# A change to a kernel

A Trainium2 kernel in Tile for eight cores. Each change is traced through the code before it is run; then its result is given, and at the end why.

## The inputs

From the reference program:

~~~python
kernel_name = 'mk_prb_d1_jaxref_r8_a74348'
~~~

The reference program's inputs, by name, type and shape, before any split over the cores:

~~~text
L0_attn_x: bfloat16 [8, 512, 128]
L0_attn_Wqkv: bfloat16 [384, 128]
L0_attn_bqkv: bfloat16 [384]
L0_attn_Wo: bfloat16 [128, 128]
L0_attn_bo: bfloat16 [128]
L0_ffn_Wqkv: bfloat16 [6, 128, 3072]
L0_ffn_q_scale: bfloat16 [6, 64]
L0_ffn_k_scale: bfloat16 [6, 64]
L0_ffn_Wo: bfloat16 [6, 1024, 128]
L0_ffn_ln_g: bfloat16 [6, 128]
L0_ffn_ln_b: bfloat16 [6, 128]
L0_ffn_W1: bfloat16 [6, 128, 682]
L0_ffn_b1: bfloat16 [6, 682]
L0_ffn_W2: bfloat16 [6, 341, 128]
L0_ffn_b2: bfloat16 [6, 128]
~~~

## The kernel

This version passes the check below. Parts that the changes do not touch are left out, as marked.

~~~python
import math
import numpy as np
import concourse.bass as bass
import concourse.tile as tile
from concourse import mybir
BF = mybir.dt.bfloat16
F32 = mybir.dt.float32
A = mybir.AluOpType
AF = mybir.ActivationFunctionType
NPBF = mybir.dt.np(BF)
# ... lines 11 to 16 stand in the diff
    half = np.arange(0, DH, 2, dtype=np.float64)
    inv_freq = 1.0 / 10000.0 ** (half / DH)
    t = np.arange(S, dtype=np.float64)
    fr = t[:, None] * inv_freq[None, :]
    base = (half + 0.4 * DH) / (1.4 * DH)
    sc = base[None, :] ** ((t[:, None] - S // 2) / 16.0)
    cos, sin = np.cos(fr).T, np.sin(fr).T
# ... lines 24 to 27 left out
def _masks():
    p = np.arange(128)[:, None]
    i = np.arange(64)[None, :]
    m0 = np.where((p >= i) & (p <= i + 32), 0.0, -1e30)
    m1 = np.where((p >= i + 32) & (p <= i + 64), 0.0, -1e30)
    mf = np.where(p >= 32, m0, -1e30)
    full = np.broadcast_to(np.stack([m0, m1], 1)[:, None], (128, 4, 2, 64))
# ... lines 35 to 48 stand in the diff
            t = max(t, d.end + self.SYNC)
        if op.alloc:
            pool, n = op.alloc
            fr = sorted(self.slots[pool])
            if len(fr) < n:
                return None
            t = max(t, fr[n - 1] + self.SYNC)
        return t
    def emit(self, op):
        t = self.start(op)
        if op.alloc:
            pool, n = op.alloc
            self.slots[pool] = sorted(self.slots[pool])[n:]
        self.eng[op.eng] = t + op.cost
        op.end = t + op.cost + op.lat
        for d in op.free:
            pool, n = d.alloc
            self.slots[pool] += [op.end] * n
def kernel(tc, ins, outs):
    nc = tc.nc
    out = outs[0]
    PS = bass.MemoryType.PSUM
    tabD = nc.inline_tensor(_tables(), name="rot_tables")
    maskD = nc.inline_tensor(_masks(), name="band_masks")
    identD = nc.inline_tensor(np.eye(128).astype(NPBF), name="ident_bf")
# ... lines 74 to 80 left out
    for hg in range(4):
# ... lines 82 to 85 left out
    for hg in range(4):
        oh[:, hg, hg::4] = 1.0
    ohD = nc.inline_tensor(oh.astype(NPBF), name="onehot_head")
    import contextlib
    st = contextlib.ExitStack()
    with st:
        cst = st.enter_context(tc.tile_pool(name="cst", bufs=1))
        wp = st.enter_context(tc.tile_pool(name="wp", bufs=2))
# ... lines 94 to 101 stand in the diff
        def act(*a, **k):
            return nc.scalar.activation(*a, **k)
        def after(later, earlier):
            tc.add_manual_dep(later.ins, earlier.ins.name,
                              mybir.DependencyInfo(mybir.DependencyClass.NoSync, mybir.DependencyReason.DATA), reason="order")
        drp = st.enter_context(tc.tile_pool(name="drp", bufs=2, space=bass.MemoryType.DRAM))
# ... lines 108 to 155 stand in the diff
        nc.sync.dma_start(bct[:], bcD[:, :, :])
        oht = cst.tile([128, 4, 32], BF, name="oht")
# ... lines 158 to 163 stand in the diff
        nc.vector.memset(eps[:], 1e-5)
# ... lines 165 to 196 stand in the diff
            nc.vector.bn_stats(stt[:, c, :], xf[:, c, :])
            nc.vector.bn_aggr(mv[:, c, :], stt[:, c, :])
# ... lines 199 to 216 stand in the diff
            nc.tensor.transpose(pv_[:, i, 0:6], vp[:, i, :], ident[0:6, 0:6])
        vec = cst.tile([128, 13, 6], F32, name="vec")
        nc.vector.tensor_copy(vec[:], pv_[:, :, 0:6])
        lnb = cst.tile([128, 6], BF, name="lnb")
        nc.vector.tensor_copy(lnb[:], vec[:, 5, :])
        rt, w1g, b1p = [], [], []
        def prep_layer(l):
# ... lines 224 to 234 left out
            for m, (o, n) in enumerate(MB):
                nc.tensor.matmul(pb[0:n, m:m + 1], lhsT=w1[l][:, o:o + n], rhs=lnb[:, l:l + 1], start=True, stop=True)
                nc.tensor.matmul(pb[0:n, 3 + m:4 + m], lhsT=w1[l][:, NI + o:NI + o + n], rhs=lnb[:, l:l + 1], start=True, stop=True)
            t = wp.tile([128, 6], F32, name="b1p_", tag="b1p")
            for m, (o, n) in enumerate(MB):
                nc.vector.tensor_tensor(t[0:n, m:6:3], pb[0:n, m:6:3], vec[0:n, 7 + m:13:3, l], A.add)
            b1p.append(t)
        K = [kp.tile([128, 2, 4, 32 + S], BF, name="K", tag="K") for i in range(2)]
# ... lines 243 to 253 stand in the diff
                small_ = small[:, hf, :]
                def table(k):
                    return rt[l][:, k:k + 2, lo:lo + HT].unsqueeze(2).to_broadcast([128, 2, 4, HT])
                raw, rb, m2t = {}, {}, {}
                evs = {0: [], 1: []}
                def project(kind, j):
                    if j == 0:
                        raw[kind] = sb.tile([128, 2, 4, HT], BF, name="raw", tag=T("raw"), bufs=2)
                    for half in range(2):
                        p = Op("PE", 0.43, dx0, alloc=("gen", 1))
                        yield p
                        ps = gen.tile([128, 2, HT], F32, name="psqk", tag="gen")
# ... lines 266 to 272 left out
                def square(kind, j, out):
# ... lines 274 to 279 left out
                    for half in range(2):
                        for i in range(2):
                            hg = 2 * j + i
                            nc.tensor.matmul(small_[32 * hg:32 * hg + 32], lhsT=e4t[:], rhs=sq[:, half, i, :],
                                             start=(half == 0), stop=(half == 1), tile_position=(0, 32 * hg), skip_group_check=True)
                    out.append(n)
                def norm(kind, deps, out):
                    o1 = Op("DVE", 0.33, deps)
# ... lines 288 to 294 stand in the diff
                    act(rc[:], n2s[:], AF.Exp, scale=-0.5)
                    out += [o2, rc]
                def spread(kind, o2, rc, out):
                    rb[kind] = sb.tile([128, 4, HT], BF, name="rb", tag=T("rb"), bufs=2)
# ... lines 299 to 348 left out
                vns, vss, vd = [], [], []
                for cc in range(HT // 128):
# ... lines 351 to 374 left out
                    vd.append(d)
                yield from rot_add(0, qa[:])
                yield from rot_norm(0, qa[:], rbq, Qd)
                pT = sb.tile([128, 2, 4, 4, 2, 64], BF, name="pT", tag=T("m2"), bufs=1)
                ex = []
                for cc in range(2):
# ... lines 381 to 391 stand in the diff
                        q = Op("PE", 0.95, Qd + Kd)
                        yield q
                        for hg in range(4):
                            for j in range(2):
                                k0 = 128 * c + 32 * j
                                q0 = 128 * cc + 64 * j
                                for half in range(2):
                                    for g in gs:
# ... lines 400 to 409 stand in the diff
                for hg in range(4):
                    for g in range(4):
# ... lines 412 to 423 stand in the diff
                nc.sync.dma_start(dd[:, :], dx[:])
                r = Op("SP", 1.1, [w], lat=2.0)
                yield r
                rd = sb.tile([128, 2, 4, HT], BF, name="rd", tag=T("qa"), bufs=1)
                for hh in range(2):
                    src = dd[64 * hh:64 * hh + 64, :].rearrange("(o q x) t -> o q (x t)", o=1, q=2)[:, :, 0:4 * HT]
                    nc.sync.dma_start(rd[64 * hh:64 * hh + 64].rearrange("p q a t -> p q (a t)"), src.to_broadcast([64, 2, 4 * HT]))
                att = sb.tile([128, 8, HT], BF, name="att", tag=T("raw"), bufs=2)
# ... lines 432 to 440 stand in the diff
                                for hh in range(2):
                                    pair = 2 * hg + q
                                    nc.tensor.matmul(po[64 * hh:64 * hh + 64, hg, q, :],
                                                     lhsT=vt[:, 128 * pair + 64 * hh:128 * pair + 64 * hh + 64],
                                                     rhs=pT[:, cc, 2 * q + hh, hg, j, :],
                                                     start=True, stop=True, tile_position=(0, 64 * hh), skip_group_check=True)
# ... lines 447 to 463 left out
                plo = Op("PE", 0.22, [x1], alloc=("gen", 1))
                yield plo
                pl = gen.tile([128, 2, HT], F32, name="pl", tag="gen")
                nc.tensor.matmul(pl[:, 0, :], lhsT=cen[:], rhs=xf_[:, lo:lo + HT], start=True, stop=True)
                o = Op("ACT", 0.27, [plo])
                yield o
                sq2 = sm.tile([128, HT], BF, name="sq2", tag=T("sq2"))
                act(sq2[:], pl[:, 0, :], AF.Square)
# ... lines 472 to 508 stand in the diff
                p2 = gen.tile([128, HT], F32, name="p2", tag="gen")
                for m, (o_, n) in enumerate(MB):
                    nc.tensor.matmul(p2[:], lhsT=w2[l][0:n, m, :], rhs=hT[0:n, m, :], start=(m == 0), stop=(m == 2))
                o = Op("DVE", 0.8, [p2o], free=[p2o])
                yield o
                nc.vector.scalar_tensor_tensor(Xa[:, lo:lo + HT], p2[:], vec[:, 6, l:l + 1], Xb[:, lo:lo + HT], A.add, A.add)
                if l < DEPTH - 1:
                    shift_copy(Xa, xs[0], lo, lo + HT)
                dx0 = [o]
        attnT = cst.tile([128, S], F32, name="attnT")
# ... lines 519 to 527 stand in the diff
            wqp = cst.tile([128, 2, 16, 32], BF, name="wqp")
            nc.gpsimd.memset(wqp[:], 0.0)
            yield Op("DVE", 0.4)
            for i in range(2):
                nc.vector.tensor_copy(wqp[:, i, :, 0:8], wT[:, :, 8 * i:8 * i + 8])
            xv = xnT[:].rearrange("p (a g t) -> p g a t", g=4, t=32)
# ... lines 534 to 542 stand in the diff
                                             start=True, stop=True, tile_position=(0, 32 * g), skip_group_check=True)
                    yield Op("DVE", 0.6, [p], free=[p])
                    nc.vector.tensor_tensor(qk[i][:, :, 4 * r8:4 * r8 + 4, :].rearrange("p a r t -> p r a t"),
                                            ps[:].rearrange("p r (a t) -> p r a t", t=32),
# ... lines 547 to 555 stand in the diff
                                     rhs=wT[:, rho:16:4, 16:24], start=True, stop=True, tile_position=(0, 32 * rho), skip_group_check=True)
            yield Op("DVE", 0.6, [p], free=[p])
            nc.vector.tensor_tensor(vm[:, :, :, 0:8], ps[:], bv[:].unsqueeze(1).to_broadcast([128, 16, 4, 8]), A.add)
            ones32 = cst.tile([128, 32], BF, name="ones32")
# ... lines 560 to 568 stand in the diff
                                         start=True, stop=True, tile_position=(0, 32 * g), skip_group_check=True)
                yield Op("DVE", 0.6, [p], free=[p])
                nc.vector.tensor_copy(woT[:, 4 * r4:4 * r4 + 4, :], pt[:])
            bof = cst.tile([128, 1], F32, name="bof")
# ... lines 573 to 579 stand in the diff
                    lastn = None
                    pend = []
                    def numden():
                        g, h, b2, e, pe = pend.pop(0)
                        n = Op("PE", 0.86, [e])
                        yield n
                        for j in range(2):
                            b = 2 * b2 + j
                            nc.tensor.matmul(nd[32 * g:32 * g + 32, 0, :], lhsT=vm[:, h, b, :], rhs=pe[:, j, :], start=(b == 0), stop=False,
                                             tile_position=(0, 32 * g), skip_group_check=True)
                            nc.tensor.matmul(nd[32 * g:32 * g + 32, 1, :], lhsT=ones32[:], rhs=pe[:, j, :], start=False, stop=(b == 3),
# ... lines 591 to 607 stand in the diff
                            pend.append((g, h, b2, e, pe))
                            if len(pend) > 1:
# ... lines 610 to 622 stand in the diff
                pg = pnd.tile([128, 4, 32], F32, name="pg", tag="nd")
                for r in range(16):
                    nc.tensor.matmul(pg[:], lhsT=woT[32 * g:32 * g + 32, r, :], rhs=vals[32 * g:32 * g + 32, :, r, :],
# ... lines 626 to 636 stand in the diff
                        yield Op("DVE", 0.54)
                        nc.vector.tensor_scalar(t[:, 4 * k + half, :], tabs[:, 2 * k, :], vec[:, 2 * k + half, l:l + 1], None, A.mult)
                        nc.vector.tensor_scalar(t[:, 4 * k + 2 + half, :], tabs[:, 2 * k + 1, :], vec[:, 2 * k + half, l:l + 1],
                                                -1.0 if half else 1.0, A.mult, A.mult)
                rt.append(t)
                yield Op("DVE", 0.31, [d])
                t = wp.tile([128, 682], BF, name="w1g_", tag="w1g")
                nc.vector.tensor_scalar(t[:], w1[l][:], vec[:, 4, l:l + 1], None, A.mult)
                w1g.append(t)
                p = Op("PE", 0.5, [d], alloc=("gen", 1))
                yield p
                pb = gen.tile([128, 6], F32, name="pb", tag="gen")
                for m, (o, n) in enumerate(MB):
                    nc.tensor.matmul(pb[0:n, m:m + 1], lhsT=w1[l][:, o:o + n], rhs=lnb[:, l:l + 1], start=True, stop=True)
                    nc.tensor.matmul(pb[0:n, 3 + m:4 + m], lhsT=w1[l][:, NI + o:NI + o + n], rhs=lnb[:, l:l + 1], start=True, stop=True)
                yield Op("DVE", 0.3, [p], free=[p])
                t = wp.tile([128, 6], F32, name="b1p_", tag="b1p")
                for m, (o, n) in enumerate(MB):
# ... lines 655 to 665 stand in the diff
        def allowed(k):
            n = cnt[k]
            if held[k]:
                return True
            bdone = "B" not in streams
            if k == "A":
                if n % NL == 0 and n > 0 and len(b1p) <= n // NL:
# ... lines 673 to 717 stand in the diff
~~~

## The check

Each version is built for the chip and then run in the instruction-level simulator with its race detector on. The run must end, and the outputs must be finite and agree with the reference within bounds. A version can fail by a data race, a semaphore race, a deadlock, NaN or inf, wrong values, a read of memory that it has not written, or a refusal by the build. The simulator fills memory that was never written with NaN and refuses most reads of bytes that still belong to an earlier tile. Tile gives a tile its slot at its first write; tiles of one tag take their slots in the order in which the code first writes them, while other ready work may be reordered; a deadlock over slots is found when the kernel is built.

## Change 1, to the kernel above

~~~diff
--- before.py
+++ after.py
@@ -11,6 +11,7 @@
 DEPTH, NH, DH, S, D, NI = 6, 16, 64, 512, 128, 341
 MB = [(0, 128), (128, 128), (256, 85)]
 HT = 256
+LOG_LIM = 43.0
 def input_shard_spec():
     return {"L0_attn_x": (("core_a", "core_b", "hbm"), None, None)}
 def _tables():
@@ -35,14 +36,20 @@
     first = np.broadcast_to(np.stack([mf, m1], 1)[:, None], (128, 4, 2, 64))
     return np.stack([full, first], 0).reshape(2, 128, 512).astype(NPBF)
 class Op:
-    def __init__(self, eng, cost, deps=(), alloc=None, free=(), lat=0.0):
-        self.eng, self.cost, self.deps, self.alloc, self.free, self.lat = eng, cost, deps, alloc, free, lat
+    def __init__(self, eng, cost, deps=(), alloc=None, free=(), lat=0.0, tbl=0):
+        cost *= 0.65 if eng == "PE" else 1.0
+        self.eng, self.cost, self.deps, self.alloc, self.free, self.lat, self.tbl = eng, cost, deps, alloc, free, lat, tbl
         self.end = 0.0
 class Merger:
     SYNC = 0.15
     def __init__(self, caps):
         self.eng = {}
         self.slots = {k: [0.0] * n for k, n in caps.items()}
+    def ready(self, op):
+        t = self.eng.get(op.eng, 0.0)
+        for d in op.deps:
+            t = max(t, d.end + self.SYNC)
+        return t
     def start(self, op):
         t = self.eng.get(op.eng, 0.0)
         for d in op.deps:
@@ -94,8 +101,7 @@
         kp = st.enter_context(tc.tile_pool(name="kp", bufs=2))
         sb = st.enter_context(tc.tile_pool(name="sb", bufs=2))
         sm = st.enter_context(tc.tile_pool(name="sm", bufs=1))
-        gen = st.enter_context(tc.tile_pool(name="gen", bufs=4, space=PS))
-        pss = st.enter_context(tc.tile_pool(name="pss", bufs=2, space=PS))
+        gen = st.enter_context(tc.tile_pool(name="gen", bufs=6, space=PS))
         psm = st.enter_context(tc.tile_pool(name="psm", bufs=1, space=PS))
         small = psm.tile([128, 2, HT], F32, name="small")
         pnd = st.enter_context(tc.tile_pool(name="pnd", bufs=1, space=PS))
@@ -108,48 +114,47 @@
         nc.scalar.preload_act_table_set("natural_log_exp_and_others")
         x_tok = cst.tile([128, 4, 128], BF, name="x_tok")
         nc.sync.dma_start(x_tok[:], ins["L0_attn_x"][0].rearrange("(c p) d -> p c d", p=128))
-        ident = cst.tile([128, 128], BF, name="ident")
-        nc.sync.dma_start(ident[:], identD[:, :])
         identF = cst.tile([128, 128], F32, name="identF")
         nc.sync.dma_start(identF[:], identFD[:, :])
+        tabs = cst.tile([128, 4, S], BF, name="tabs")
+        nc.scalar.dma_start(tabs[:], tabD[:, :, :].rearrange("k p t -> p k t"))
+        ident = cst.tile([128, 128], BF, name="ident")
+        nc.scalar.dma_start(ident[:], identD[:, :])
         wqkv, wo, w1, w2 = [], [], [], []
         Wq, Wod, W1d, W2d = ins["L0_ffn_Wqkv"], ins["L0_ffn_Wo"], ins["L0_ffn_W1"], ins["L0_ffn_W2"]
-        def load_layer(l, q=nc.sync):
+        def load_qkv(l, q):
             t = wp.tile([128, 3072], BF, name="wqkv_", tag="wqkv")
             for half in range(2):
                 q.dma_start(t[:, 1024 * half:1024 * half + 1024].rearrange("p (h j) -> p h j", j=32),
-                                  Wq[l][:, 0:2048].rearrange("p (h x j) -> p x h j", x=2, j=32)[:, half])
+                            Wq[l][:, 0:2048].rearrange("p (h x j) -> p x h j", x=2, j=32)[:, half])
             q.dma_start(t[:, 2048:3072], Wq[l][:, 2048:3072])
             wqkv.append(t)
+        def load_rest(l, q):
+            t = wp.tile([128, 682], BF, name="w1_", tag="w1")
+            q.dma_start(t[:], W1d[l])
+            w1.append(t)
             t = wp.tile([128, 8, 128], BF, name="wo_", tag="wo")
             q.dma_start(t[:], Wod[l].rearrange("(p r) d -> r p d", r=128))
             wo.append(t)
-            t = wp.tile([128, 682], BF, name="w1_", tag="w1")
-            q.dma_start(t[:], W1d[l])
-            w1.append(t)
             t = wp.tile([128, 3, 128], BF, name="w2_", tag="w2")
             q.dma_start(t[:, 0:2, :], W2d[l][0:256].rearrange("(m r) d -> r m d", r=128))
             q.dma_start(t[0:85, 2, :], W2d[l][256:341])
             w2.append(t)
-        load_layer(0)
-        tabs = cst.tile([128, 4, S], BF, name="tabs")
-        nc.sync.dma_start(tabs[:], tabD[:, :, :].rearrange("k p t -> p k t"))
+        load_qkv(0, nc.sync)
         vp = cst.tile([6, 13, 128], BF, name="vp")
         nc.vector.memset(vp[:], 0.0)
         qs, ks = ins["L0_ffn_q_scale"], ins["L0_ffn_k_scale"]
         for i, src in ((0, qs), (2, ks)):
             for half in range(2):
-                nc.scalar.dma_start(vp[:, i + half, :].rearrange("l (g j) -> l g j", j=32),
+                nc.gpsimd.dma_start(vp[:, i + half, :].rearrange("l (g j) -> l g j", j=32),
                                     src[:, 32 * half:32 * half + 32].unsqueeze(1).to_broadcast([6, 4, 32]))
-        nc.scalar.dma_start(vp[:, 4, :], ins["L0_ffn_ln_g"][:, :])
-        nc.scalar.dma_start(vp[:, 5, :], ins["L0_ffn_ln_b"][:, :])
-        nc.scalar.dma_start(vp[:, 6, :], ins["L0_ffn_b2"][:, :])
+        nc.gpsimd.dma_start(vp[:, 4, :], ins["L0_ffn_ln_g"][:, :])
+        nc.gpsimd.dma_start(vp[:, 5, :], ins["L0_ffn_ln_b"][:, :])
+        nc.gpsimd.dma_start(vp[:, 6, :], ins["L0_ffn_b2"][:, :])
         b1 = ins["L0_ffn_b1"]
-        for m, (o, n) in enumerate(MB):
-            nc.scalar.dma_start(vp[:, 7 + m, 0:n], b1[:, o:o + n])
-            nc.scalar.dma_start(vp[:, 10 + m, 0:n], b1[:, NI + o:NI + o + n])
-        masks = cst.tile([128, 2, 512], BF, name="masks")
-        nc.sync.dma_start(masks[:], maskD[:, :, :].rearrange("k p t -> p k t"))
+        for i, o in ((7, 0), (10, NI)):
+            nc.gpsimd.dma_start(vp[:, i:i + 2, :].rearrange("l a t -> l (a t)"), b1[:, o:o + 256])
+            nc.gpsimd.dma_start(vp[:, i + 2, 0:85], b1[:, o + 256:o + 341])
         e4t = cst.tile([128, 32], BF, name="e4t")
         nc.sync.dma_start(e4t[:], e4D[:, :])
         bct = cst.tile([128, 4, 128], BF, name="bct")
@@ -158,6 +163,9 @@
         nc.sync.dma_start(oht[:], ohD[:, :, :])
         cen = cst.tile([128, 128], BF, name="cen")
         nc.sync.dma_start(cen[:], cenD[:, :])
+        masks = cst.tile([128, 2, 512], BF, name="masks")
+        nc.sync.dma_start(masks[:], maskD[:, :, :].rearrange("k p t -> p k t"))
+        load_rest(0, nc.sync)
         o128 = cst.tile([128, 128], BF, name="o128")
         nc.vector.memset(o128[:], 1.0 / 128)
         eps = cst.tile([128, 1], F32, name="eps")
@@ -165,32 +173,37 @@
         nb32 = cst.tile([128, 1], F32, name="nb32")
         nc.vector.memset(nb32[:], -32.0 * math.log(2.0))
         nb64 = cst.tile([128, 1], F32, name="nb64")
-        nc.vector.memset(nb64[:], -64.0 * math.log(2.0))
+        nc.vector.memset(nb64[:], -48.0 * math.log(2.0))
+        acc = cst.tile([128, HT], F32, name="acc")
+        nc.vector.memset(acc[:], 0.0)
         wm = cst.tile([128, 3, 128], BF, name="wm")
-        nc.scalar.dma_start(wm[:], ins["L0_attn_Wqkv"][:, :].rearrange("(k p) d -> p k d", p=128))
+        nc.gpsimd.dma_start(wm[:], ins["L0_attn_Wqkv"][:, :].rearrange("(k p) d -> p k d", p=128))
         wom = cst.tile([128, 16, 32], BF, name="wom")
-        nc.gpsimd.memset(wom[:], 0.0)
-        nc.scalar.dma_start(wom[:, :, 0:8], ins["L0_attn_Wo"][:, :].rearrange("o (r e) -> o r e", e=8))
+        nc.vector.memset(wom[:], 0.0)
+        nc.gpsimd.dma_start(wom[:, :, 0:8], ins["L0_attn_Wo"][:, :].rearrange("o (r e) -> o r e", e=8))
         bqk = cst.tile([128, 2, 16], BF, name="bqk")
-        nc.gpsimd.memset(bqk[:], 0.0)
+        nc.vector.memset(bqk[:], 0.0)
         bm = ins["L0_attn_bqkv"][:].rearrange("(r c) -> c r", c=24)
         for g in range(4):
             for i in range(2):
                 with nc.allow_non_contiguous_dma(reason="small bias"):
-                    nc.scalar.dma_start(bqk[32 * g:32 * g + 8, i, :], bm[8 * i:8 * i + 8, :])
+                    nc.gpsimd.dma_start(bqk[32 * g:32 * g + 8, i, :], bm[8 * i:8 * i + 8, :])
         bv = cst.tile([128, 4, 8], BF, name="bv")
         bvs = ins["L0_attn_bqkv"][:].rearrange("(b g c) -> g b c", g=4, c=24)
         for g in range(4):
-            nc.scalar.dma_start(bv[32 * g:32 * g + 32, :, :], bvs[g:g + 1, :, 16:24].to_broadcast([32, 4, 8]))
+            nc.gpsimd.dma_start(bv[32 * g:32 * g + 32, :, :], bvs[g:g + 1, :, 16:24].to_broadcast([32, 4, 8]))
         bo = cst.tile([128, 1], BF, name="bo")
-        nc.scalar.dma_start(bo[:], ins["L0_attn_bo"][:].unsqueeze(1))
+        nc.gpsimd.dma_start(bo[:], ins["L0_attn_bo"][:].unsqueeze(1))
         X = [cst.tile([128, S], F32, name=f"X{i}") for i in range(2)]
         xs = [cst.tile([128, S], BF, name=f"xs{i}") for i in range(2)]
         xnT = cst.tile([128, S], BF, name="xnT")
         for t in xs:
             nc.vector.memset(t[64:128, 0:1], 0.0)
-        xf = sb.tile([128, 4, 128], F32, name="xf", tag="xf", bufs=2)
-        nc.vector.tensor_copy(xf[:], x_tok[:])
+        def load_xf():
+            t = sb.tile([128, 4, 128], F32, name="xf", tag="xf", bufs=2)
+            nc.vector.tensor_copy(t[:], x_tok[:])
+            return t
+        xf = load_xf()
         stt = sm.tile([128, 4, 6], F32, name="stt")
         mv = cst.tile([128, 4, 2], F32, name="mv")
         for c in range(4):
@@ -199,18 +212,20 @@
         rs = cst.tile([128, 4], F32, name="rs")
         nc.scalar.activation(rs[:], mv[:, :, 1], AF.Ln, bias=eps[:])
         nc.scalar.activation(rs[:], rs[:], AF.Exp, scale=-0.5)
-        xn = sb.tile([128, 4, 128], F32, name="xn", tag="xf", bufs=2)
-        for c in range(4):
-            nc.vector.tensor_scalar(xn[:, c, :], xf[:, c, :], mv[:, c, 0:1], rs[:, c:c + 1], A.subtract, A.mult)
-            pt = gen.tile([128, 512], F32, name="pt", tag="gen")
-            nc.tensor.transpose(pt[:, 0:128], xn[:, c, :], identF[:])
-            nc.vector.tensor_copy(X[0][:, 128 * c:128 * c + 128], pt[:, 0:128])
+        def init_x(xf):
+            xn = sb.tile([128, 4, 128], F32, name="xn", tag="xf", bufs=2)
+            for c in range(4):
+                nc.vector.tensor_scalar(xn[:, c, :], xf[:, c, :], mv[:, c, 0:1], rs[:, c:c + 1], A.subtract, A.mult)
+                pt = gen.tile([128, 512], F32, name="pt", tag="gen")
+                nc.tensor.transpose(pt[:, 0:128], xn[:, c, :], identF[:])
+                nc.vector.tensor_copy(X[0][:, 128 * c:128 * c + 128], pt[:, 0:128])
+            shift_copy(X[0], xs[0], 0, 256)
+            shift_copy(X[0], xs[0], 256, 512)
         def shift_copy(Xt, xst, lo, hi):
             nc.vector.tensor_copy(xst[0:64, lo:hi], Xt[0:64, lo:hi])
             a = max(lo, 1)
             nc.vector.tensor_copy(xst[64:128, a:hi], Xt[64:128, a - 1:hi - 1])
-        shift_copy(X[0], xs[0], 0, 256)
-        shift_copy(X[0], xs[0], 256, 512)
+        init_x(xf)
         nc.vector.tensor_copy(xnT[:], X[0][:])
         pv_ = gen.tile([128, 13, 8], BF, name="pv_", tag="gen")
         for i in range(13):
@@ -243,11 +258,26 @@
         for t in K:
             nc.gpsimd.memset(t[:, :, :, 0:32], 0.0)
         vnat_prev = {}
-        def half_stream(hf):
+        def safe_exp(dst, ss, hf):
+            for hg in range(4):
+                sT = sm.tile([128, 128], F32, name="sT", tag=f"lv{hf}")
+                nc.vector.tensor_copy(sT[:], ss[:, hg].rearrange("p j t -> p (j t)"))
+                pt = gen.tile([128, 128], F32, name="sTp", tag="gen")
+                nc.tensor.transpose(pt[:], sT[:], identF[:])
+                mx = sm.tile([128, 1], F32, name="mx", tag="mx")
+                nc.vector.tensor_reduce(mx[:], pt[:], mybir.AxisListType.X, A.max)
+                sh = sm.tile([128, 128], F32, name="sh", tag=f"dl{hf}")
+                nc.vector.tensor_scalar(sh[:], pt[:], mx[:], None, A.subtract)
+                eb = sm.tile([128, 128], BF, name="eb", tag=f"xh{hf}")
+                act(eb[:], sh[:], AF.Exp, scale=8.0)
+                p2 = gen.tile([128, 128], BF, name="eTp", tag="gen")
+                nc.tensor.transpose(p2[:], eb[:], ident[:])
+                nc.vector.tensor_copy(dst[:, hg].rearrange("p j t -> p (j t)"), p2[:])
+        def half_stream(hf, layers, safe=False):
             lo = HT * hf
             T = lambda n: f"{n}{hf}"
             dx0 = []
-            for l in range(DEPTH):
+            for l in layers:
                 xsl = xs[0]
                 Kt = K[l % 2]
                 Ks = Kt[:, :, :, 32 + lo:32 + lo + HT]
@@ -288,7 +318,7 @@
                     yield o1
                     n2s = sm.tile([128, HT], F32, name="n2s", tag=T("n2s"))
                     nc.vector.tensor_scalar(n2s[:], small_, 1e-24, None, A.max)
-                    o2 = Op("ACT", 0.31 + 0.05 + 0.31, [o1])
+                    o2 = Op("ACT", 0.31 + 0.05 + 0.31, [o1], tbl=1)
                     yield o2
                     act(n2s[:], n2s[:], AF.Ln)
                     rc = sm.tile([128, HT], BF, name="rc", tag=T("rc"))
@@ -381,11 +411,11 @@
                     c = lo // 128 + cc
                     for gp in range(2):
                         gs = (2 * gp, 2 * gp + 1)
-                        m = Op("PE", 0.86, alloc=("ss", 2))
+                        m = Op("PE", 0.86, alloc=("gen", 2))
                         yield m
                         sss = {}
                         for g in gs:
-                            ss = pss.tile([128, 4, 2, 64], F32, name="ss", tag="ss")
+                            ss = gen.tile([128, 4, 2, 64], F32, name="ss", tag="gen")
                             nc.tensor.matmul(ss[:].rearrange("p a b t -> p (a b t)"), lhsT=ident[:],
                                              rhs=masks[:, 1 if c == 0 else 0, :], start=True, stop=False, skip_group_check=True)
                             sss[g] = ss
@@ -400,10 +430,13 @@
                                         nc.tensor.matmul(sss[g][:, hg, j, :], lhsT=Kt[32 * g:32 * g + 32, half, hg, k0:k0 + 128],
                                                          rhs=qa[32 * g:32 * g + 32, half, hg, q0:q0 + 64],
                                                          start=False, stop=(half == 1), tile_position=(32 * g, 0), skip_group_check=True)
-                        e = Op("ACT", 0.96, [q], free=[m])
+                        e = Op("ACT", 0.96, [q], free=[m], tbl=1)
                         yield e
                         for g in gs:
-                            act(pT[:, cc, g], sss[g][:], AF.Exp, scale=8.0)
+                            if safe:
+                                safe_exp(pT[:, cc, g], sss[g], hf)
+                            else:
+                                act(pT[:, cc, g], sss[g][:], AF.Exp, scale=8.0)
                         ex.append(e)
                 n = Op("PE", 0.86, ex)
                 yield n
@@ -412,12 +445,18 @@
                         cg = 64 * (g % 2) + 32 * (g // 2)
                         nc.tensor.matmul(small_[cg:cg + 32].rearrange("p (c t) -> p c t", c=2), lhsT=oht[:, hg, :], rhs=pT[:, :, g, hg].rearrange("p c j t -> p c (j t)"),
                                          start=(hg == 0), stop=(hg == 3), tile_position=(0, cg), skip_group_check=True)
-                a_ = Op("ACT", 0.26 + 0.05 + 0.4, [n])
+                n = Op("DVE", 0.33, [n])
+                yield n
+                dl = sm.tile([128, HT], F32, name="dl", tag=T("dl"))
+                nc.vector.tensor_scalar(dl[:], small_, 2.0 ** 95, 2.0 ** -40, A.min, A.max)
+                a_ = Op("ACT", 0.26 + 0.05 + 0.4, [n], tbl=1)
                 yield a_
-                dl = sm.tile([128, HT], F32, name="dl", tag=T("dl"))
-                act(dl[:], small_, AF.Ln, scale=2.0 ** -32)
+                act(dl[:], dl[:], AF.Ln, scale=2.0 ** -32)
                 dx = sm.tile([128, HT], BF, name="dx", tag=T("dx"))
                 act(dx[:], dl[:], AF.Exp, scale=-1.0, bias=nb32[:])
+                if not safe:
+                    yield Op("POOL", 0.6, [a_])
+                    nc.gpsimd.tensor_tensor(acc[:], acc[:], dl[:], A.abs_max)
                 w = Op("SP", 0.55, [a_], lat=2.0)
                 yield w
                 dd = drp.tile([128, HT], BF, name="dd", tag=T("dd"))
@@ -432,9 +471,9 @@
                 ad = []
                 for cc in range(HT // 128):
                     for j in range(2):
-                        p = Op("PE", 0.48, [r, vd[cc]], alloc=("ss", 1))
+                        p = Op("PE", 0.48, [r, vd[cc]], alloc=("gen", 1))
                         yield p
-                        po = pss.tile([128, 4, 2, 64], F32, name="po", tag="ss")
+                        po = gen.tile([128, 4, 2, 64], F32, name="po", tag="gen")
                         vt = vns[cc] if j else vss[cc]
                         for hg in range(4):
                             for q in range(2):
@@ -472,37 +511,41 @@
                 o = Op("PE", 0.22, [o])
                 yield o
                 nc.tensor.matmul(pl[:, 1, :], lhsT=o128[:], rhs=sq2[:], start=True, stop=True)
-                o = Op("ACT", 0.7, [o])
+                o = lvo = Op("ACT", 0.7, [o], tbl=1)
                 yield o
                 lv = sm.tile([128, HT], F32, name="lv", tag=T("lv"))
                 act(lv[:], pl[:, 1, :], AF.Ln, bias=eps[:])
                 act(lv[:], lv[:], AF.Exp, scale=-0.5)
-                o = Op("DVE", 0.33, [o], free=[plo])
+                gt = Op("ACT", 1.28, alloc=("gen", 3), tbl=1)
+                yield gt
+                nc.scalar.preload_act_table_set("gelu_and_others")
+                ph = [gen.tile([128, 2, HT], F32, name="ph", tag="gen") for _ in range(3)]
+                o = Op("DVE", 0.33, [lvo], free=[plo])
                 yield o
                 xh = sm.tile([128, HT], BF, name="xh", tag=T("xh"))
                 nc.vector.tensor_tensor(xh[:], pl[:, 0, :], lv[:], A.mult)
-                po_ = Op("PE", 1.28, [o], alloc=("gen", 3))
+                po_ = Op("PE", 1.28, [o])
                 yield po_
                 hT = sb.tile([128, 3, HT], BF, name="hT", tag=T("hT"), bufs=1)
-                ph = [gen.tile([128, 2, HT], F32, name="ph", tag="gen") for _ in range(3)]
                 gate = [ph[0][:, 0, :], ph[0][:, 1, :], ph[1][:, 0, :]]
                 val = [ph[2][:, 0, :], ph[2][:, 1, :], ph[1][:, 1, :]]
                 for base, dst in ((NI, gate), (0, val)):
                     for m, (o_, n) in enumerate(MB):
                         nc.tensor.matmul(dst[m][0:n], lhsT=w1g[l][:, base + o_:base + o_ + n], rhs=xh[:], start=True, stop=True)
-                g_ = Op("ACT", 1.28 + 1.1, [po_], lat=0.0)
-                yield g_
-                gls = []
+                gls, hd = [], []
                 for m, (o_, n) in enumerate(MB):
+                    g_ = Op("ACT", 0.36, [po_, gt])
+                    yield g_
                     gl = sm.tile([128, HT], BF, name="gl", tag=T("gl"), bufs=3)
                     act(gl[0:n, :], gate[m][0:n], AF.Gelu, bias=b1p[l][0:n, 3 + m:4 + m])
                     gls.append(gl)
+                    hd.append(g_)
                 pre = Op("ACT", 1.28)
                 yield pre
                 nc.scalar.preload_act_table_set("natural_log_exp_and_others")
-                o = Op("DVE", 1.2, [g_], free=[po_])
-                yield o
                 for m, (o_, n) in enumerate(MB):
+                    o = Op("DVE", 0.39, [hd[m]], free=[gt] if m == 2 else [])
+                    yield o
                     nc.vector.scalar_tensor_tensor(hT[0:n, m, :], val[m][0:n], b1p[l][0:n, m:m + 1], gls[m][0:n, :], A.add, A.mult)
                 p2o = Op("PE", 0.64, [o], alloc=("gen", 1))
                 yield p2o
@@ -519,9 +562,9 @@
         def main_attn():
             wT = cst.tile([128, 16, 24], BF, name="wT")
             for k in range(3):
-                p = Op("PE", 0.11, alloc=("ss", 1))
+                p = Op("PE", 0.11, alloc=("gen", 1))
                 yield p
-                pt = pss.tile([128, 128], BF, name="ptb", tag="ss")
+                pt = gen.tile([128, 128], BF, name="ptb", tag="gen")
                 nc.tensor.transpose(pt[:], wm[:, k, :], ident[:])
                 yield Op("DVE", 0.2, [p], free=[p])
                 nc.vector.tensor_copy(wT[:].rearrange("p r c -> p (r c)")[:, 128 * k:128 * k + 128], pt[:])
@@ -534,9 +577,9 @@
             qk = [cst.tile([128, 4, 16, 32], BF, name=f"qkm{i}") for i in range(2)]
             for i in range(2):
                 for r8 in range(4):
-                    p = Op("PE", 0.5, alloc=("ss", 1))
+                    p = Op("PE", 0.5, alloc=("gen", 1))
                     yield p
-                    ps = pss.tile([128, 4, 128], F32, name="pmq", tag="ss")
+                    ps = gen.tile([128, 4, 128], F32, name="pmq", tag="gen")
                     for r in range(4):
                         for g in range(4):
                             nc.tensor.matmul(ps[32 * g:32 * g + 32, r, :], lhsT=wqp[:, i, 4 * r8 + r, :], rhs=xv[:, g],
@@ -547,9 +590,9 @@
                                             bqk[:, i, 4 * r8:4 * r8 + 4].unsqueeze(2).unsqueeze(3).to_broadcast([128, 4, 4, 32]), A.add)
             vm = cst.tile([128, 16, 4, 32], BF, name="vm")
             nc.gpsimd.memset(vm[:], 0.0)
-            p = Op("PE", 1.8, alloc=("ss", 1))
+            p = Op("PE", 1.8, alloc=("gen", 1))
             yield p
-            ps = pss.tile([128, 16, 4, 8], F32, name="pmv", tag="ss")
+            ps = gen.tile([128, 16, 4, 8], F32, name="pmv", tag="gen")
             for h in range(16):
                 for rho in range(4):
                     nc.tensor.matmul(ps[32 * rho:32 * rho + 32, h], lhsT=xnT[:, 32 * h:32 * h + 32],
@@ -560,9 +603,9 @@
             nc.gpsimd.memset(ones32[:], 1.0)
             woT = cst.tile([128, 16, 128], BF, name="woT")
             for r4 in range(4):
-                p = Op("PE", 0.5, alloc=("ss", 1))
+                p = Op("PE", 0.5, alloc=("gen", 1))
                 yield p
-                pt = pss.tile([128, 4, 128], F32, name="pmw", tag="ss")
+                pt = gen.tile([128, 4, 128], F32, name="pmw", tag="gen")
                 for r in range(4):
                     for g in range(4):
                         nc.tensor.matmul(pt[32 * g:32 * g + 32, r, :], lhsT=wom[:, 4 * r4 + r, :], rhs=ident[:],
@@ -573,7 +616,34 @@
             nc.vector.tensor_copy(bof[:], bo[:])
             vals = cst.tile([128, 4, 16, 32], BF, name="vals")
             vflat = vals[:].rearrange("p a r t -> p a (r t)")
-            nd_done = []
+            ms.update(qk=qk, vm=vm, ones32=ones32, woT=woT, bof=bof, vals=vals, vflat=vflat)
+            yield from main_loop(False)
+        def safe_head(nd, a, g, qh):
+            qk, vm, ones32 = ms["qk"], ms["vm"], ms["ones32"]
+            for rb in range(2):
+                s_ = gen.tile([128, 512], F32, name="pms2", tag="gen")
+                r0 = 8 * qh + 4 * rb
+                nc.tensor.matmul(s_[:], lhsT=qk[0][32 * g:32 * g + 32, a, r0:r0 + 4, :].rearrange("p r t -> p (r t)"),
+                                 rhs=qk[1][32 * g:32 * g + 32, a].rearrange("p r t -> p (r t)"), start=True, stop=True, tile_position=(32 * g, 0))
+                mx = sm.tile([128, 1], F32, name="mx", tag="mx")
+                nc.vector.tensor_reduce(mx[:], s_[:], mybir.AxisListType.X, A.max)
+                nmx = sm.tile([128, 1], F32, name="nmx", tag="nmx")
+                nc.vector.tensor_scalar(nmx[:], mx[:], -1.0 / math.sqrt(8.0), None, A.mult)
+                ev = sb.tile([128, 4, 128], BF, name="pe", tag="pe", bufs=3)
+                act(ev[:].rearrange("p b k -> p (b k)"), s_[:], AF.Exp, scale=1.0 / math.sqrt(8.0), bias=nmx[:])
+                p2 = gen.tile([128, 4, 128], BF, name="eTm", tag="gen")
+                for b in range(4):
+                    nc.tensor.transpose(p2[:, b, :], ev[:, b, :], ident[:])
+                pe = sb.tile([128, 4, 128], BF, name="pe", tag="pe", bufs=3)
+                nc.vector.tensor_copy(pe[:], p2[:])
+                for b in range(4):
+                    nc.tensor.matmul(nd[32 * g:32 * g + 32, 0, 128 * rb:128 * rb + 128], lhsT=vm[:, 4 * a + g, b, :], rhs=pe[:, b, :],
+                                     start=(rb == 0 and b == 0), stop=False, tile_position=(0, 32 * g), skip_group_check=True)
+                    nc.tensor.matmul(nd[32 * g:32 * g + 32, 1, 128 * rb:128 * rb + 128], lhsT=ones32[:], rhs=pe[:, b, :],
+                                     start=False, stop=(rb == 1 and b == 3), tile_position=(0, 32 * g), skip_group_check=True)
+        ms = {}
+        def main_loop(safe):
+            qk, vm, ones32, woT, bof, vals, vflat = (ms[k] for k in ("qk", "vm", "ones32", "woT", "bof", "vals", "vflat"))
             for a in range(4):
                 for qh in range(2):
                     nd = pnd.tile([128, 2, 256], F32, name="nd", tag="nd")
@@ -591,17 +661,21 @@
                                              tile_position=(0, 32 * g), skip_group_check=True)
                         return n
                     for g in range(4):
+                        if safe:
+                            safe_head(nd, a, g, qh)
+                            yield
+                            continue
                         h = 4 * a + g
                         qv = qk[0][32 * g:32 * g + 32, a, 8 * qh:8 * qh + 8, :].rearrange("p r t -> p (r t)")
                         for b2 in range(2):
-                            p = Op("PE", 0.43, alloc=("ss", 1))
+                            p = Op("PE", 0.43, alloc=("gen", 1))
                             yield p
-                            s_ = pss.tile([128, 2, 256], F32, name="pms", tag="ss")
+                            s_ = gen.tile([128, 2, 256], F32, name="pms", tag="gen")
                             for j in range(2):
                                 b = 2 * b2 + j
                                 nc.tensor.matmul(s_[:, j, :], lhsT=qk[1][32 * g:32 * g + 32, a, 4 * b:4 * b + 4, :].rearrange("p r t -> p (r t)"),
                                                  rhs=qv, start=True, stop=True, tile_position=(32 * g, 0))
-                            e = Op("ACT", 0.48, [p], free=[p])
+                            e = Op("ACT", 0.48, [p], free=[p], tbl=1)
                             yield e
                             pe = sb.tile([128, 2, 256], BF, name="pe", tag="pe", bufs=3)
                             act(pe[:], s_[:], AF.Exp, scale=1.0 / math.sqrt(8.0))
@@ -610,13 +684,20 @@
                                 lastn = yield from numden()
                     while pend:
                         lastn = yield from numden()
-                    o = Op("ACT", 0.75, [lastn])
+                    o = Op("DVE", 0.33, [lastn] if lastn else [])
                     yield o
                     l_ = sm.tile([128, 256], F32, name="l_", bufs=1)
-                    act(l_[:], nd[:, 1, :], AF.Ln, scale=2.0 ** -64)
-                    act(l_[:], l_[:], AF.Exp, scale=-1.0, bias=nb64[:])
+                    nc.vector.tensor_scalar(l_[:], nd[:, 1, :], 2.0 ** 111, 2.0 ** -20, A.min, A.max)
+                    o = Op("ACT", 0.75, [o], tbl=1)
+                    yield o
+                    act(l_[:], l_[:], AF.Ln, scale=2.0 ** -48)
+                    l2_ = sm.tile([128, 256], F32, name="l2_", bufs=1)
+                    act(l2_[:], l_[:], AF.Exp, scale=-1.0, bias=nb64[:])
+                    if not safe:
+                        yield Op("POOL", 0.6, [o])
+                        nc.gpsimd.tensor_tensor(acc[:], acc[:], l_[:], A.abs_max)
                     yield Op("DVE", 0.33, [o])
-                    nc.vector.tensor_tensor(vflat[:, a, 256 * qh:256 * qh + 256], nd[:, 0, :], l_[:], A.mult)
+                    nc.vector.tensor_tensor(vflat[:, a, 256 * qh:256 * qh + 256], nd[:, 0, :], l2_[:], A.mult)
             for g in range(4):
                 p = Op("PE", 0.9)
                 yield p
@@ -626,11 +707,12 @@
                                      start=(r == 0), stop=(r == 15), tile_position=(32 * g, 0))
                 yield Op("DVE", 0.2, [p])
                 nc.vector.tensor_scalar(attnT[:].rearrange("p (a g t) -> p g a t", g=4, t=32)[:, g], pg[:], bof[:], None, A.add)
-        def prep_stream():
-            for l in range(1, DEPTH):
+        def prep_stream(layers):
+            for l in layers:
                 d = Op("POOL", 8.0, lat=4.0)
                 yield d
-                load_layer(l, nc.gpsimd)
+                load_qkv(l, nc.gpsimd)
+                load_rest(l, nc.gpsimd)
                 t = wp.tile([128, 8, S], BF, name="rt_", tag="rt")
                 for k in range(2):
                     for half in range(2):
@@ -655,11 +737,11 @@
                     nc.vector.tensor_tensor(t[0:n, m:6:3], pb[0:n, m:6:3], vec[0:n, 7 + m:13:3, l], A.add)
                 b1p.append(t)
         prep_layer(0)
-        mg = Merger({"gen": 4, "ss": 2})
-        streams = {"A": half_stream(0), "B": half_stream(1), "M": main_attn(), "P": prep_stream()}
-        NL = 91
+        mg = Merger({"gen": 6})
+        streams = {"A": half_stream(0, range(DEPTH)), "B": half_stream(1, range(DEPTH)), "M": main_attn(), "P": prep_stream(range(1, DEPTH))}
+        NL = 98
         LAGN = NL // 2
-        NM = 249
+        NM = 265
         cnt = {k: 0 for k in streams}
         pend = {}
         held = {k: 0 for k in streams}
@@ -673,45 +755,84 @@
                     return False
                 return bdone or n + 12 < cnt["B"] + NL
             if k == "B":
-                return "A" not in streams or n + LAGN <= cnt["A"]
+                return "A" not in streams or cnt["A"] >= (LAGN if n == 0 else n + 10)
             if k == "M":
-                return "A" not in streams or n * NL * (DEPTH - 1) <= cnt["A"] * NM
-            return bdone or cnt["B"] >= NL * (len(b1p) - 1)
+                return "A" not in streams or n * NL * (DEPTH - 2) <= cnt["A"] * NM
+            return bdone or (cnt["B"] >= NL * (len(b1p) - 1) and cnt["A"] > 60)
         with tc.manual_schedule():
             for k in list(streams):
                 if k == "P":
                     pend[k] = next(streams[k])
                 else:
                     pend[k] = next(streams[k])
+            lock = None
             while streams:
                 best = None
+                want = {}
+                for k in "AB":
+                    if k in streams and pend[k].alloc and allowed(k):
+                        pool = pend[k].alloc[0]
+                        want[pool] = min(want.get(pool, (1e9, k)), (mg.ready(pend[k]), k))
                 for k in streams:
                     if not allowed(k):
                         continue
                     t = mg.start(pend[k])
-                    if t is None:
+                    if t is None or (pend[k].tbl and lock not in (None, k)):
                         continue
-                    t += {"A": 0.0, "B": 0.0, "M": 0.3, "P": 0.6}[k]
+                    if pend[k].alloc and not held[k]:
+                        w, who = want.get(pend[k].alloc[0], (1e9, k))
+                        if who != k and w < t + (1.3 if k in "MP" else 0.0):
+                            continue
+                    t += {"A": 0.6 if cnt["A"] - cnt["B"] > 50 else 0.0, "B": 0.0, "M": 0.3, "P": 0.6}[k]
                     if best is None or t < best[0]:
                         best = (t, k)
                 assert best is not None, (cnt, {k: (v.eng, v.alloc) for k, v in pend.items()}, mg.slots)
                 k = best[1]
                 mg.emit(pend[k])
+                if pend[k] .eng == "ACT" and pend[k].cost == 1.28:
+                    lock = k if pend[k].alloc else None
                 held[k] += (1 if pend[k].alloc else 0) - len(pend[k].free)
                 cnt[k] += 1
                 try:
                     pend[k] = next(streams[k])
                 except StopIteration:
                     del streams[k], pend[k]
+        fm = cst.tile([128, 1], F32, name="fm")
+        nc.vector.tensor_reduce(fm[:], acc[:], mybir.AxisListType.X, A.max)
+        fp = gen.tile([128, 128], F32, name="fp", tag="gen")
+        nc.tensor.transpose(fp[0:1, :], fm[:], identF[:])
+        fs = cst.tile([1, 2], F32, name="fs")
+        nc.vector.tensor_reduce(fs[:, 0:1], fp[0:1, :], mybir.AxisListType.X, A.max)
+        flag = cst.tile([1, 1], mybir.dt.int32, name="flag")
+        nc.vector.tensor_scalar(flag[:], fs[:, 0:1], LOG_LIM, None, A.is_gt)
+        redo = nc.values_load(flag[0:1, 0:1], min_val=0, max_val=1)
+        with tc.If(redo > 0, preferred_fallthrough_block=False):
+            for lst in (wqkv, wo, w1, w2, rt, w1g, b1p):
+                lst.clear()
+            init_x(load_xf())
+            for _ in main_loop(True):
+                pass
+            for l in range(DEPTH):
+                for _ in prep_stream([l]):
+                    pass
+                for hf in range(2):
+                    for _ in half_stream(hf, [l], safe=True):
+                        pass
         mine = cst.tile([128, 4, 128], BF, name="mine")
-        nc.vector.tensor_tensor(attnT[:], attnT[:], X[0][:], A.add)
-        for c in range(4):
-            pt = gen.tile([128, 128], F32, name="ptf", tag="gen")
-            nc.tensor.transpose(pt[:], attnT[:, 128 * c:128 * c + 128], identF[:])
-            nc.vector.tensor_tensor(mine[:, c, :], pt[:], x_tok[:, c, :], A.add)
-        every = kp.tile([128, 8, 512], BF, name="every", tag="K")
-        with tc.collective(replica_groups=[list(range(8))], shared_outs=[every[:]], sems=1) as cc:
-            (recv,) = cc.sems
-            cc.remote_dma_broadcast_einops(every[:], mine[:].rearrange("p c d -> p (c d)"), remote_sem=recv, repeat="R p f -> S p R f")
-            cc.wait_inc(recv, 16, acquire=[every[:]])
-        nc.sync.dma_start(out.rearrange("b (c p) d -> p b c d", p=128), every[:].rearrange("p b (c d) -> p b c d", c=4))
+        for hf in range(2):
+            lo = HT * hf
+            nc.vector.tensor_tensor(attnT[:, lo:lo + HT], attnT[:, lo:lo + HT], X[0][:, lo:lo + HT], A.add)
+            for c in (2 * hf, 2 * hf + 1):
+                pt = gen.tile([128, 128], F32, name="ptf", tag="gen")
+                nc.tensor.transpose(pt[:], attnT[:, 128 * c:128 * c + 128], identF[:])
+                nc.vector.tensor_tensor(mine[:, c, :], pt[:], x_tok[:, c, :], A.add)
+        every = [kp.tile([128, 8, 256], BF, name=f"every{i}", tag="K") for i in range(2)]
+        with tc.collective(replica_groups=[list(range(8))], shared_outs=[every[0][:], every[1][:]], sems=2) as cc:
+            for hf in range(2):
+                cc.remote_dma_broadcast_einops(every[hf][:], mine[:, 2 * hf:2 * hf + 2, :].rearrange("p c d -> p (c d)"), remote_sem=cc.sems[hf], repeat="R p f -> S p R f")
+            for hf in range(2):
+                cc.wait_inc(cc.sems[hf], 16, acquire=[every[hf][:]])
+        ov = out.rearrange("b (c p) d -> p b c d", p=128)
+        for hf in range(2):
+            for c in range(2):
+                nc.sync.dma_start(ov[:, :, 2 * hf + c, :], every[hf][:].rearrange("p b (c d) -> p b c d", c=2)[:, :, c, :])
~~~

### Trace

1. Hunks in order.
- Constants: `LOG_LIM = 43.0`.
- `Op` and `Merger`: a `tbl` mark, PE cost scaled by 0.65, and a `ready` method.
- Pools: `gen` goes from 4 to 6 PSUM banks and `pss` disappears.
- Loads: `load_layer` splits into `load_qkv` and `load_rest`. DMAs move between the SP, ACT and Pool queues, and the `b1` loads into `vp` are merged.
- Constants on chip: `nb64` becomes -48 ln 2, `acc` [128,256] F32 is added, and two memsets move to VectorE.
- Init: `load_xf` and `init_x` become functions.
- `safe_exp` is added, using tags `lv`, `dl`, `xh`, `mx` and `gen`. `half_stream` takes `layers` and `safe`.
- Former `ss` users use `gen`. The denominator is clamped, then goes through Ln and Exp, and `acc` collects |ln|.
- FFN: `gt` reserves three `gen` slots early; the gelu and multiply ops are split.
- Main attention: `main_loop`, `safe_head`, `l2_`.
- Scheduler: `NL` 98, `NM` 265, `want`, `lock`.
- Tail: a flag, `tc.If`, a redo, two `every` tiles, two semaphores and four output DMAs.

2. PSUM space. `gen` has 6 slots. `small` is [128,2,256] F32, 2048 bytes, one bank. `nd` is also 2048 bytes in one bank. The sum 6 + 1 + 1 is the 8 banks that the Trainium skill gives per partition. The largest new tiles, `s_` [128,512] F32 and `ss` [128,4,2,64] F32, are exactly 2048 bytes.

3. Op counts against constants. Per layer the additions are: DVE clamp +1, POOL +1, `gt` +1, gelu from 1 to 3 ops (+2), multiply from 1 to 3 ops (+2). That is 7, and 91 + 7 = 98 = `NL`. In the main loop there are 8 trips (a, qh), each with a DVE clamp and a POOL op: 16, and 249 + 16 = 265 = `NM`. Both agree.

4. Can slots deadlock in the merged schedule? A tight moment has A holding `plo` (1) and wanting `gt` (3), B holding `plo` or `m` (1 or 2), and M and P holding one each. Six slots can be short at that moment. Holders can still run: `if held[k]: return True`, and the `want` skip applies only under `not held[k]`. B's `e` frees its two, M's `e` frees its one, and P's DVE op frees its one. If both halves hold only `plo`, four slots are left once M and P release, so one `gt` fits.

5. Can the table lock close a cycle? `lock = k if pend[k].alloc else None` is set at `gt` and cleared at `pre`, the only ACT ops whose cost equals 1.28 (PE scaling does not touch them). Between them the owner runs `o`, `po_` and three `g_`, none with an alloc or `tbl`. The owner therefore never waits on the others before `pre`. Its next alloc, `p2o`, comes after `free=[gt] if m == 2`. No cycle.

6. Can the lead rules stall every stream? A stops when n + 12 reaches cnt B + 98, a lead of 86; B needs a lead of only 10, so B runs. At n = 98, A needs `len(b1p)` above 1. P for layer 1 needs cnt B ≥ 0 and cnt A > 60, which holds. At n = 196 P needs cnt B ≥ 98, and B may reach 186. At the last boundary, n = 490, it needs 392 and B may reach 480. P loads layer L into the `wp` slot of layer L-2 only once B has finished that layer. The rule holds.

7. `ph` is reserved at `gt` but first written in `po_`. Does another stream's first write in between take its slot? The merger subtracts three at `gt`, so later allocs are admitted only against what remains, and a tile's real slot is taken at its first write. First writes go `ph[0]`, `ph[0]`, `ph[1]`, `ph[2]`, in creation order. The last readers, `val[0..2]`, are issued directly after the op that frees `gt`, before any other stream resumes. Closed.

8. Denominator path. `dl` is written by VectorE from `small_`, whose four quadrants are covered by `cg` = 0, 64, 32, 96. Ln runs in place and `dx` reads it. Then `nc.gpsimd.tensor_tensor(acc[:], acc[:], dl[:], A.abs_max)` reads SBUF only, which respects the rule that GpSimd cannot touch PSUM. `acc` is memset first, and each Q7 core stays on its own partitions. Whether GpSimd takes `abs_max` the Trainium skill does not say; nothing printed refuses it.

9. Values. `dl` = ln(den · 2^-32), and exp(-dl - 32 ln 2) = 1/den. In the main loop, scale 2^-48 is matched by `nb64` at -48 ln 2, again 1/den. `l2_` now feeds the product, while `acc` keeps the log from `l_`. The clamps span 2^-40..2^95 and 2^-20..2^111, so Ln sees at most 2^63.

10. Does the branch run? For a main denominator of a few hundred, |ln| is about 33.3 - 6 = 27. For the band attention with moderate scores it is near 20, and exceeding 43 needs a denominator below about e^-20.8. With ordinary inputs the flag is 0, though the drawn inputs are not printed. The branch must still build and be correct.

11. Redo indices. The seven lists are cleared and `prep_stream([l])` appends entry l before `half_stream(hf, [l])` reads it. `init_x` rebuilds `X[0]` and `xs[0]`. The zero column `xs[64:128, 0]` stays, since `shift_copy` starts at 1. Half 1 of layer l copies column 255 after half 0 of layer l wrote it and before layer l+1. `vnat_prev` and the choice of `Xa` are in omitted lines.

12. `safe_exp` slots: two `ss`, one `sTp` and one `eTp` are at most 4 of 6 in program order. The borrowed tags hold smaller tiles (512 of 1024 bytes, 256 of 512) and each is read before its next writer. The scores [key, q] are transposed, the row maximum subtracted, and the result transposed back: the layout `pT` needs. The bf16 transpose has an even unit-step output, which satisfies the warning about paired slots.

13. `safe_head` accumulation. For quadrant g, `start=(rb == 0 and b == 0)` clears the bank's bits once. Later first writes to columns 128.., and to `nd[.., 1, ..]`, find clear bits and overwrite; b = 1..3 add. `p2` holds four transposes, which accumulate nothing. `lastn` stays None and is handled by `[lastn] if lastn else []`.

14. Flag chain. `fm` [128,1] is transposed to `fp[0:1, :]`, and only that row is reduced into `fs[:, 0:1]`. The unwritten `fs` column 1 is never read. `flag` is written in full before `values_load`.

15. Loads. `vp[:, 7:9]` takes b1 columns 0:256 and `vp[:, 9, 0:85]` takes 256:341; the second group starts at 341 and ends at 682. Memsets of `vp`, `wom` and `bqk` precede their DMAs, and Tile orders them. The Pool queue may issue plain DMAs.

16. Names. `init_x` calls `shift_copy`, defined after it but before the first call. `ms = {}` is executed before any generator starts, and `ms.update` precedes `main_loop`.

17. Tail. The two `every` tiles are 4096 bytes each in K slots of 8704 bytes, with bufs=2, so both fit once K is released. Each half has its own semaphore with one broadcast and one wait of 16, the count that one broadcast had before. Different increments cannot meet one wait. `ov[:, :, 2*hf + c, :]` for (0,0), (0,1), (1,0), (1,1) covers chunks 0 to 3 once, with matching [128,8,128] shapes.

18. Weighing. No certain fault was found. The riskiest new access is the early `gt` reservation across a shared six-slot pool, closed by the `held` rule and `free=[gt] if m == 2`. What remains is builder acceptance of GpSimd `abs_max` and of the large conditional block. The forecast is that the run ends with correct values.

Verdict before the run: it passes the check (chance of passing: 72 in 100).

### Result

The version was refused by the build.

~~~text
AssertionError: tensor_tensor on nc.gpsimd: abs_max with in0 dt.float32, in1 dt.float32 and out dt.float32 has no Pool-engine datapath: with a floating-point out the Pool engine runs only pow, or add, subtract and mult on floating-point inputs (neuron-cc: NCC_IBIR766 "the Pool engine only supports pow/add/subtract/mult for float TensorTensor", or NCC_IXCG966 / NCC_IXCG083 when in0 is a 32- or 64-bit integer); use nc.vector.tensor_tensor
~~~

## Trying a fix

The message refuses a `tensor_tensor` on `nc.gpsimd`: `abs_max` with in0, in1 and out all float32 has no Pool datapath, since a floating-point output leaves only pow, add, subtract and mult there. Change 1 adds two such lines. `half_stream` folds `dl[:]` into `acc[:]`, and `main_loop` folds `l_[:]` into `acc[:]`; both operands are F32 tiles in SBUF. Step 8 left the operation open and checked only memory access. The message names one instruction, but either line is refusable by the same rule. This repair is to keep the running maximum of |ln|, which sets `flag`. Add, subtract or mult on Pool cannot give that maximum in one instruction, so both lines move to `nc.vector`, as the message advises, and their `Op` entries name DVE.

~~~diff
--- before.py
+++ after.py
@@ -456,6 +456,6 @@
                 act(dx[:], dl[:], AF.Exp, scale=-1.0, bias=nb32[:])
                 if not safe:
-                    yield Op("POOL", 0.6, [a_])
-                    nc.gpsimd.tensor_tensor(acc[:], acc[:], dl[:], A.abs_max)
+                    yield Op("DVE", 0.33, [a_])
+                    nc.vector.tensor_tensor(acc[:], acc[:], dl[:], A.abs_max)
                 w = Op("SP", 0.55, [a_], lat=2.0)
                 yield w
@@ -695,6 +695,6 @@
                     act(l2_[:], l_[:], AF.Exp, scale=-1.0, bias=nb64[:])
                     if not safe:
-                        yield Op("POOL", 0.6, [o])
-                        nc.gpsimd.tensor_tensor(acc[:], acc[:], l_[:], A.abs_max)
+                        yield Op("DVE", 0.33, [o])
+                        nc.vector.tensor_tensor(acc[:], acc[:], l_[:], A.abs_max)
                     yield Op("DVE", 0.33, [o])
                     nc.vector.tensor_tensor(vflat[:, a, 256 * qh:256 * qh + 256], nd[:, 0, :], l2_[:], A.mult)
~~~

VectorE performs the same fold on full-width SBUF tiles, so the flag keeps its meaning, and no yield is added or removed: `NL` stays 98 and `NM` 265. No memory is added. The engine and cost of two entries change, which can reorder the merged streams, but the rules for `gen` slots still hold. The larger risk is a second fault that the refusal hid, in the conditional redo or in left-out lines that it reuses. A pass remains more likely than not. Chance of passing: 72 in 100.

The patched version stopped with an error in the simulator.

~~~text
concourse.bass_interp.WorkerFailure: Worker process crashed during simulation: 1 (exit code 1), 2 (exit code 1), 3 (exit code 1), 4 (exit code 1), 5 (exit code 1), 6 (exit code 1), 7 (exit code 1), 8 (exit code 1)
Worker 1 raised NotImplementedError: DVE TensorTensor wait:S[Activation_88]>=41 out=[dt.float32@acc_172_set:[[256, 128], [1, 256]]] in=[dt.float32@acc_172_set:[[256, 128], [1, 256]], dt.float32@dl_780_set:[[256, 128], [1, 256]]] op=AluOpType.abs_max  layer=timed_kernel: abs_max has no VectorE implementation on trn2 (neuron-cc rejects it); use GpSimd
(The other workers' errors are in this exception's `raised`, and on stderr.)
~~~

### A second try, on top of the first

The refusal by the build is gone, and a fault behind it shows: the first patch fell short because moving the fold to `nc.vector` kept an operation which that engine lacks on trn2. The simulator stops at the DVE TensorTensor of `acc_172_set` and `dl_780_set`, both float32: `abs_max` has no VectorE implementation. Its advice to use GpSimd cannot hold for these dtypes, since the build refused exactly that. The line in `main_loop` that reads `l_[:]` has the same slip. This repair is to give max(acc, |x|) without `abs_max`. As |x| is the larger of x and -x, `acc` takes the maximum with the log, the log is negated in place, and `acc` takes the maximum again. After `dx` or `l2_` is made, no printed line reads that log.

~~~diff
--- before.py
+++ after.py
@@ -456,6 +456,8 @@
                 act(dx[:], dl[:], AF.Exp, scale=-1.0, bias=nb32[:])
                 if not safe:
-                    yield Op("DVE", 0.33, [a_])
-                    nc.vector.tensor_tensor(acc[:], acc[:], dl[:], A.abs_max)
+                    yield Op("DVE", 0.99, [a_])
+                    nc.vector.tensor_tensor(acc[:], acc[:], dl[:], A.max)
+                    nc.vector.tensor_scalar(dl[:], dl[:], -1.0, None, A.mult)
+                    nc.vector.tensor_tensor(acc[:], acc[:], dl[:], A.max)
                 w = Op("SP", 0.55, [a_], lat=2.0)
                 yield w
@@ -695,6 +697,8 @@
                     act(l2_[:], l_[:], AF.Exp, scale=-1.0, bias=nb64[:])
                     if not safe:
-                        yield Op("DVE", 0.33, [o])
-                        nc.vector.tensor_tensor(acc[:], acc[:], l_[:], A.abs_max)
+                        yield Op("DVE", 0.99, [o])
+                        nc.vector.tensor_tensor(acc[:], acc[:], l_[:], A.max)
+                        nc.vector.tensor_scalar(l_[:], l_[:], -1.0, None, A.mult)
+                        nc.vector.tensor_tensor(acc[:], acc[:], l_[:], A.max)
                     yield Op("DVE", 0.33, [o])
                     nc.vector.tensor_tensor(vflat[:, a, 256 * qh:256 * qh + 256], nd[:, 0, :], l2_[:], A.mult)
~~~

Only maximum and multiply remain, and `acc` starts at 0, so it ends as the largest |ln| and `flag` keeps its meaning. Tile orders the in-place negation behind the read by the Exp that makes `dx` or `l2_`. One yield per site keeps `NL` 98 and `NM` 265, and no tile is added. The build has already accepted the conditional block. A race or wrong values later in the run could still appear, but a pass is more likely. Chance of passing: 80 in 100.

The patched version passed the check.

The run confirms both folds on VectorE without `abs_max`; the patched version was not run on a chip. It cures the fault, keeps the test, but gives up folding on Pool. Whether the redo ran is not shown. "checked only memory access": step 8 also checked the memset and the cores' partitions. "a fault behind it": the first patch introduced it. "no printed line reads that log": the fold reads it. Lines 447 to 463 of `half_stream` are left out, so the print does not show whether one of them reads the negated `dl`; that part rests on the run that passed.

## Why change 1 failed

The messages give two rules. On Pool, a `tensor_tensor` with a floating-point output runs only pow, or add, subtract and mult on floating-point inputs. VectorE has no `abs_max` on trn2 either, so for these operands the operation has to be rewritten, not moved. Before the change nothing needed protecting: `acc` did not exist, and the logarithm of the denominator was never folded into a maximum.

On a chip. The build refuses this version, so no program exists and nothing reaches a chip.

The trace in hindsight. Step 8 went wrong. It asked the right question, "Whether GpSimd takes `abs_max`", and closed it with "nothing printed refuses it", so the absence of a rule served as permission. Step 18 named the same doubt again but ranked it below a pass. The printed code gave no precedent for the call: the other Pool instructions printed are memsets and DMAs, so no printed line shows a floating-point `tensor_tensor` on Pool being accepted (some lines are left out). Someone knowing the builder's Pool list would have found the refusal before the run. The PSUM and core-to-partition checks in step 8 were sound but do not decide whether the operation is legal.

The first try repeated the slip on another engine: it took the first message's advice as proof that VectorE has the operation. The patched version uses `A.max` and `A.mult`, which the printed code already gives to VectorE in other instructions.

Step 10 is also incomplete. For the band attention, exceeding 43 does not need a denominator below about e^-20.8; one above about e^65.2 does it too, and the clamp at 2^95, about e^65.8, lets it through. This did not affect the result. Step 7 is loose as well: only the reader of `val[2]` is issued after the op that frees `gt`, while the readers of `val[0]` and `val[1]` are issued after the two earlier multiply ops; its conclusion still holds. Step 6 gives B's lead as 10, but B's first op needs `LAGN`, which is 49; that is still below A's limit of 86. The counts in step 3 hold.

To carry over. When a change puts an elementwise instruction on an engine, check the operation together with its dtypes on that engine, and check again before moving it: for a floating-point `tensor_tensor` output Pool allows only pow, or add, subtract and mult on floating-point inputs, and VectorE has no `abs_max` on trn2, so a maximum of absolute values has to be rewritten, for instance as two maxima around a negation.
